# A change to a kernel

A Trainium2 kernel in Tile for eight cores. Each change is traced through the code before it is run; then its result is given, and at the end why.

## The kernel

This version passes the check below. Lines that stand in the diff are not repeated here, as marked.

~~~python
import numpy as np
import concourse.bass as bass
import concourse.tile as tile
from concourse import mybir
from concourse.kernels.custom_comms.mesh import tile_mesh_allgather_device
F = mybir.dt.float32
B = mybir.dt.bfloat16
H = mybir.dt.float16
I32 = mybir.dt.int32
ACT = mybir.ActivationFunctionType
OP = mybir.AluOpType
AX = mybir.AxisListType
EPS = 1e-5
WINDOW = 125
CAP = 64
NS = 7 * CAP
RT8 = float(np.sqrt(8.0))
def input_shard_spec():
    return {"L0_attn_x": (None, ("core_a", "core_b", "hbm"), None)}
def _consts():
    import ml_dtypes
    i = np.arange(128)
    ident = np.eye(128)
    ustrict = (i[:, None] < i[None, :]).astype(np.float64)
    rm = np.zeros((128, 128))
    for e in range(128):
        j = e % 8
        if j < 4:
            rm[e + 4, e] = -1.0
        else:
            rm[e - 4, e] = 1.0
    own = ((i[None, :] - i[:, None] >= 0) & (i[None, :] - i[:, None] < WINDOW)).astype(np.float64)
    prev = ((i[None, :] + 128 - i[:, None]) < WINDOW).astype(np.float64)
    hd = i // 8
    before = (hd // 4) * 4 + (hd % 4 + 3) % 4
    bdrot = (hd[:, None] == before[None, :]).astype(np.float64)
    c1 = np.concatenate([ident, ustrict], 1).astype(ml_dtypes.bfloat16)
# ... lines 38 to 44 stand in the diff
        t = np.arange(256) + c * 256
        f = t[None, :] * inv[i % 4][:, None]
        tab[c, :, 0:256] = np.cos(f)
        tab[c, :, 256:512] = np.sin(f)
        tab[c, :, 512:640] = prev * (1.0 if c > 0 else 0.0)
        tab[c, :, 640:642] = 1.0 if c > 0 else 0.0
    return c1, c2, cf, tab.astype(np.float16)
class K:
    pass
# ... lines 54 to 65 stand in the diff
    def __call__(self, out, lhsT, rhs, stop=False):
        self.nc.tensor.matmul(out, lhsT=lhsT, rhs=rhs, start=self.start, stop=stop, skip_group_check=True)
        self.start = False
def moe(k, src, last, hooks, warm):
    nc, tc, wp, pp, dp = k.nc, k.tc, k.wp, k.pp, k.dp
    sfx = "_m2" if last else "_m1"
# ... lines 72 to 113 stand in the diff
    warm(5 if last else 2)
    sl = dp.tile([128, 2, 8], F, name="sl" + sfx)
# ... lines 116 to 184 stand in the diff
    tok = (lambda b: slice(b, None, 2)) if last else (lambda b: slice(b * 128, (b + 1) * 128))
    y = dp.tile([128, 4, 128], B, name="y" + sfx)
    ps = dp.tile([128, 4], F, name="psl" + sfx)
    pq = pp.tile([128, 4], F, name="pq", tag="b")
    yp = pp.tile([128, 4, 128], F, name="yp", tag="b")
    acc = pp.tile([128, 2, 128], F, name="acc", tag="b")
    add = Acc(nc)
# ... lines 192 to 210 stand in the diff
                o = (i * 4 + c) * CAP
                nc.tensor.matmul(yp[i * CAP:(i + 1) * CAP, g, :], lhsT=hts[g][:, o:o + CAP], rhs=k.Wd[:, 2 * g + i, c, :], start=(c == 0), stop=(c == 3))
    def eY(g):
        w = NE[g] * CAP
        nc.scalar.activation(y[0:w, g, :], yp[0:w, g, :], ACT.Copy, scale=ps[0:w, g:g + 1])
    def eC(g):
        w = NE[g] * CAP
        for b in range(2):
# ... lines 219 to 225 stand in the diff
            ww = min(128, NS - 128 * gg)
            nc.tensor.matmul(pq[0:ww, gg:gg + 1], lhsT=P[:, b, gg * 128:gg * 128 + ww], rhs=ph[:, b:b + 1], start=(b == 0), stop=(b == 1))
# ... lines 228 to 234 stand in the diff
            add(acc[:, b, :], hs[:, c, tok(b)], k.Wd_s[:, c, :])
    if last:
        for b in range(2):
            for q in range(2):
                add(acc[64 * q:64 * q + 64, b, :], k.ident_f[:, b::2], src[:, q, :])
    else:
# ... lines 241 to 254 stand in the diff
    eC(1)
    eD(2)
    eS(3)
    eY(2)
    eC(2)
    hook("late")
    eD(3)
    eY(3)
    eC(3)
    return acc
def attention(k, x1, hooks):
    nc, tc, wp, pp, dp = k.nc, k.tc, k.wp, k.pp, k.dp
    warm = Warm(k)
    st = dp.tile([128, 2, 6], F, name="sta")
    mv = dp.tile([128, 2, 2], F, name="mva")
    for b in range(2):
        nc.vector.bn_stats(st[:, b, :], x1[:, b, :])
    for b in range(2):
        nc.vector.bn_aggr(mv[:, b, :], st[:, b, :])
    r1 = dp.tile([128, 2], F, name="r1")
    r12 = dp.tile([128, 2], F, name="r12")
    rsqrt(k, r12[:], mv[:, :, 1], EPS * EPS / (1.0 + EPS))
    rsqrt(k, r1[:], mv[:, :, 1], EPS)
    x1s = dp.tile([128, 2, 128], F, name="x1s")
    nc.vector.tensor_copy(x1s[:], x1[:])
    hooks["weights"]()
    warm(2)
    hooks["ffn"]()
    warm(3)
    zh = dp.tile([128, 2, 128], B, name="zh")
    zhp = pp.tile([128, 256], B, name="zhp", tag="b")
    hT = dp.tile([128, 256], B, name="hT")
    for b in range(2):
        nc.vector.tensor_scalar(zh[:, b, :], x1[:, b, :], mv[:, b, 0:1], r12[:, b:b + 1], OP.subtract, OP.mult)
        nc.tensor.transpose(zhp[:, b * 128:(b + 1) * 128], zh[:, b, :], k.ident)
        warm(2)
    nc.vector.tensor_scalar(hT[:], zhp[:], k.vec[:, 0:1], k.vec[:, 1:2], OP.mult, OP.add)
    zr = dp.tile([128, 2, 128], F, name="zr")
    raw = pp.tile([128, 2, 256], F, name="raw", tag="b")
    rot = pp.tile([128, 2, 256], F, name="rot", tag="b")
    for t, i in ((rot, 1), (raw, 0)):
        nc.tensor.matmul(t[:, 0, :], lhsT=k.wkT[:, i * 128:i * 128 + 128], rhs=hT[:], start=True, stop=True)
        nc.tensor.matmul(t[:, 1, :], lhsT=k.wqT[:, i * 128:i * 128 + 128], rhs=hT[:], start=True, stop=True)
    vp = pp.tile([128, 2, 128], F, name="vp", tag="b")
    for b in range(2):
        nc.tensor.matmul(vp[:, b, :], lhsT=hT[:, b * 128:(b + 1) * 128], rhs=k.wvT[:], start=True, stop=True)
    hx = k.hx
    sq = dp.tile([128, 2, 256], B, name="sq")
    trot = dp.tile([128, 2, 256], B, name="trot")
    traw = dp.tile([128, 2, 256], B, name="traw")
    kqr = dp.tile([128, 2, 256], B, name="kqr")
    kr, qr = kqr[:, 0, :], kqr[:, 1, :]
    kmx = dp.tile([128, 2], F, name="kmx")
    kq = dp.tile([128, 2], F, name="kq")
    cos = k.tab[:, 0:256].unsqueeze(1).broadcast_to([128, 2, 256])
# ... lines 310 to 393 stand in the diff
    st2 = dp.tile([128, 2, 6], F, name="st2")
    mv2 = dp.tile([128, 2, 2], F, name="mv2")
    rb = dp.tile([128, 2], F, name="rb")
    zb = dp.tile([128, 2, 128], B, name="zb")
    fps, fos = {}, {}
    xbT = dp.tile([128, 2, 128], F, name="xbT")
    def t1(qb):
        op = ops[qb]
        nc.vector.reciprocal(rd[:, qb, :], op[:, :, 8])
        nc.vector.tensor_tensor(o[:, qb, :].rearrange("p (h d) -> p h d", d=8), op[:, :, 0:8], rd[:, qb, :].unsqueeze(2).broadcast_to([128, 16, 8]), OP.mult)
        oTp = pp.tile([128, 128], B, name="oTp", tag="b")
        nc.tensor.transpose(oTp[:], o[:, qb, :], k.ident)
        return oTp
    def t2(qb, oTp):
        nc.vector.tensor_copy(oT[:, qb, :], oTp[:])
        ao = pp.tile([128, 128], F, name="ao", tag="b")
        nc.tensor.matmul(ao[:], lhsT=oT[:, qb, :], rhs=k.woT[:], start=True, stop=True)
        return ao
    def t3(qb, ao):
        nc.vector.tensor_tensor(b1[:, qb, :], ao[:], zr[:, qb, :], OP.add)
        nc.vector.bn_stats(st2[:, qb, :], b1[:, qb, :])
        nc.vector.bn_aggr(mv2[:, qb, :], st2[:, qb, :])
        rsqrt(k, rb[:, qb:qb + 1], mv2[:, qb, 1:2], EPS)
        nc.gpsimd.tensor_tensor(xb[:, qb, :], x1s[:, qb, :], b1[:, qb, :], OP.add)
    def t4(qb):
        nc.vector.tensor_scalar(zb[:, qb, :], b1[:, qb, :], mv2[:, qb, 0:1], rb[:, qb:qb + 1], OP.subtract, OP.mult)
        zbp = pp.tile([128, 128], B, name="zbp", tag="b")
        nc.tensor.transpose(zbp[:], zb[:, qb, :], k.ident)
        fp = fps[qb] = pp.tile([128, 4, 128], F, name="fp", tag="b")
        fadd = fps[qb, 0] = Acc(nc)
        for c in range(4):
            fadd(fp[:, c, :], k.b1row[0:1, c::4], k.ones[0:1, :])
        return zbp
    def t5(qb, zbp):
        nc.vector.tensor_scalar(h2T[:, qb, :], zbp[:], k.vec[:, 2:3], k.vec[:, 3:4], OP.mult, OP.add)
        for c in range(4):
            fps[qb, 0](fps[qb][:, c, :], k.w1T[:, c, :], h2T[:, qb, :], stop=True)
    def t6(qb):
# ... lines 432 to 486 stand in the diff
    k.L = pp.tile([128, 2, 8], F, name="L2", tag="b")
    def f1(qb):
        fo = fos[qb] = pp.tile([128, 128], F, name="fo", tag="b")
        nc.tensor.matmul(fo[:], lhsT=k.ones[0:1, :], rhs=k.b2s[0:1, :], start=True, stop=False)
        nc.tensor.matmul(k.L[:, qb, :], lhsT=xbT[:, qb, :], rhs=k.Wr_c[:], start=True, stop=False)
        nc.tensor.matmul(k.L[:, qb, :], lhsT=k.ones[0:1, :], rhs=k.b2r[0:1, :], start=False, stop=False)
        for c in range(4):
            nc.tensor.matmul(k.L[:, qb, :], lhsT=fT[:, qb, c, :], rhs=k.w2r[:, c, :], start=False, stop=(c == 3))
# ... lines 495 to 512 stand in the diff
    out = outs[0]
    k = K()
    k.nc, k.tc = nc, tc
    i_ = {n.replace("L0_attn_", "").replace("L0_ffn_", ""): v[:] for n, v in ins.items()}
    c1, c2, cf, tab = _consts()
    c1_d = nc.inline_tensor(c1, name="cst_1")
    c2_d = nc.inline_tensor(c2, name="cst_2")
    cf_d = nc.inline_tensor(cf, name="cst_f")
    tab_d = nc.inline_tensor(tab, name="cst_tab")
    with tc.sbuf_pool(name="w", bufs=1) as wp, tc.sbuf_pool(name="d", bufs=1) as dp, tc.psum_pool(name="ps", bufs=1) as pp0, \
            tc.manual_schedule(engines={nc.tensor.engine, nc.vector.engine, nc.scalar.engine, nc.gpsimd.engine}):
# ... lines 524 to 530 stand in the diff
        c1t = wp.tile([128, 256], B, name="c1t")
        nc.scalar.dma_start(out=c1t[:], in_=c1_d[:])
        k.ident, k.ustrict = c1t[:, 0:128], c1t[:, 128:256]
        Wr = wp.tile([128, 8], B, name="Wr")
        nc.sync.dma_start(out=Wr[:], in_=i_["Wr"])
        k.Wu_s = wp.tile([128, 512], B, name="Wu_s")
        k.Wg_s = wp.tile([128, 512], B, name="Wg_s")
        k.Wd_s = wp.tile([128, 4, 128], B, name="Wd_s")
# ... lines 539 to 547 stand in the diff
        k.Wu = wp.tile([128, 7, 512], B, name="Wu")
        k.Wg = wp.tile([128, 7, 512], B, name="Wg")
        k.Wd = wp.tile([128, 7, 4, 128], B, name="Wd")
        k.tab = wp.tile([128, 642], H, name="tab")
        c2t = wp.tile([128, 512], B, name="c2t")
        k.rm2, k.own, k.prev, k.bdrot = c2t[:, 0:128], c2t[:, 128:256], c2t[:, 256:384], c2t[:, 384:512]
        wsm = {n: wp.tile([128, 128], B, name=n + "_sb") for n in ("wk", "wq", "wv", "wo")}
        w1s = wp.tile([128, 4, 128], B, name="w1s")
# ... lines 556 to 568 stand in the diff
        pid = nc.sync.partition_id()
        nc.sync.dma_start(out=k.tab[:], in_=tab_d[bass.ds(pid, 1), :, :].rearrange("a p f -> (a p) f"))
        nc.sync.dma_start(out=wsm["wo"][:], in_=i_["wo"])
        nc.sync.dma_start(out=w2s[:], in_=i_["w2"])
        nc.sync.dma_start(out=w1s[:], in_=i_["w1"].rearrange("(p c) d -> p c d", c=4))
        gpid = nc.gpsimd.partition_id()
        k.hslot = nc.gpsimd.snap((gpid + 7) % 8)
        k.ones = wp.tile([128, 128], B, name="ones")
        nc.vector.memset(k.ones[:], 1.0)
        k.wsrc = wp.tile([128, 256], B, name="wsrc")
        nc.vector.memset(k.wsrc[:], 1.0)
        k.mhalf = wp.tile([128, 2], F, name="mhalf")
        nc.vector.memset(k.mhalf[:], -0.5)
        mcol = wp.tile([128, 128], B, name="mcol")
        nc.vector.memset(mcol[:], 1.0 / 128.0)
        k.base = wp.tile([1, 2, 8], B, name="base")
        for e in range(8):
# ... lines 586 to 591 stand in the diff
        k.Wr_hi = wp.tile([128, 8], B, name="Wr_hi")
        k.Wr_lo = wp.tile([128, 8], B, name="Wr_lo")
        k.ident_f = wp.tile([128, 128], F, name="ident_f")
        k.vec = wp.tile([128, 6], F, name="vec")
        k.wkT = wp.tile([128, 256], B, name="wkT")
        k.wqT = wp.tile([128, 256], B, name="wqT")
        k.wvT = wp.tile([128, 128], B, name="wvT")
        k.woT = wp.tile([128, 128], B, name="woT")
        k.w1T = wp.tile([128, 4, 128], B, name="w1T")
        k.w2T = wp.tile([128, 4, 128], B, name="w2T")
        k.w2r = wp.tile([128, 4, 8], B, name="w2r")
        k.b2s = wp.tile([1, 128], B, name="b2s")
        k.hx = wp.tile([128, 386], B, name="hx")
        k.every = wp.tile([128, 8, 386], B, name="every_h")
        k.hflag = wp.tile([128, 1], F, name="hflag")
        k.b2r = wp.tile([1, 8], B, name="b2rb")
        b2cs = wp.tile([128, 1], F, name="b2cs")
        w2x = wp.tile([128, 512], B, name="w2x")
        wos = wp.tile([128, 128], B, name="wos")
        def router():
# ... lines 612 to 623 stand in the diff
            nc.vector.tensor_copy(k.vec[:], vp_[:])
            nc.vector.tensor_scalar(k.vec[:, 0:1], k.vec[:, 0:1], float((1.0 + EPS) ** -0.5), None, OP.mult)
            nc.gpsimd.tensor_copy(k.ident_f[:], k.ident)
            nc.gpsimd.memset(k.hx[:, 256:258], 0.0)
            nc.gpsimd.tensor_copy(k.hx[:, 258:386], xt[:, 1, :])
            nc.gpsimd.tensor_tensor(k.b2s[:], br[:, 0, :], br[:, 1, :], OP.mult)
        def weights():
            for n, dst in (("wk", k.wkT), ("wq", k.wqT)):
                t = pp.tile([128, 256], F, name="wtp", tag="b")
                nc.tensor.matmul(t[:, 0:128], lhsT=wsm[n][:], rhs=k.ident, start=True, stop=True)
                nc.tensor.matmul(t[:, 128:256], lhsT=wsm[n][:], rhs=k.rm2, start=True, stop=True)
                nc.scalar.copy(dst[:], t[:])
            t = pp.tile([128, 128], B, name="wtp2", tag="b")
            nc.tensor.transpose(t[:], wsm["wv"][:], k.ident)
            nc.scalar.copy(k.wvT[:], t[:])
# ... lines 639 to 645 stand in the diff
                nc.tensor.transpose(t[:, c, :], w2x[:, c::4], k.ident)
            nc.scalar.copy(k.w2T[:], t[:])
            t = pp.tile([128, 4, 128], B, name="wtp3", tag="b")
            for c in range(4):
                nc.tensor.transpose(t[:, c, :], w1s[:, c, :], k.ident)
            nc.scalar.copy(k.w1T[:], t[:])
# ... lines 652 to 657 stand in the diff
                nc.tensor.matmul(t[:, c, :], lhsT=w2x[:, c::4], rhs=k.Wr_lo[:], start=False, stop=True)
            b2c = pp.tile([128, 1], F, name="b2c", tag="b")
            nc.tensor.matmul(b2c[:], lhsT=k.b2s[0:1, :], rhs=k.ones[0:1, 0:1], start=True, stop=True)
            nc.vector.tensor_copy(k.w2r[:], t[:, 0:4, :])
            nc.vector.tensor_copy(b2cs[:], b2c[:])
# ... lines 663 to 672 stand in the diff
        every = wp.tile([128, 8, 256], B, name="every")
        tile_mesh_allgather_device(tc, every[:], xo[:].rearrange("p b d -> p (b d)"), "R p f -> S p R f", replica_groups=[list(range(8))])
        nc.sync.dma_start(out=out[0].rearrange("(r p b) d -> p r (b d)", p=128, b=2), in_=every[:])
~~~

## The check

Each version is built for the chip and then run in the instruction-level simulator with its race detector on. The run must end, and the outputs must be finite and agree with the reference within bounds. A version can fail by a data race, a semaphore race, a deadlock, NaN or inf, wrong values, a read of memory that it has not written, or a refusal by the build. The simulator fills memory that was never written with NaN and refuses most reads of bytes that still belong to an earlier tile. Tile gives a tile its slot at its first write; tiles of one tag take their slots in the order in which the code first writes them, while other ready work may be reordered; a deadlock over slots is found when the kernel is built.

## Change 1, to the kernel above

~~~diff
--- before.py
+++ after.py
@@ -38,7 +38,9 @@
     c2 = np.concatenate([rm, own, prev, bdrot], 1).astype(ml_dtypes.bfloat16)
     qm = ((i[:, None] % 32) // 8 == np.arange(4)[None, :]).astype(np.float64)
     even = (qm[:, 0] + qm[:, 2])[:, None]
-    cf = np.concatenate([i[:, None], qm, even, 1.0 - even], 1).astype(np.float32)
+    c0, n0 = 75.0 * RT8 / 8.0, -1.02 / 8.0
+    odd = 1.0 - even
+    cf = np.concatenate([i[:, None], qm, even, odd, c0 * even, c0 * odd, n0 * even, n0 * odd, 0 * even + 1e-12], 1).astype(np.float32)
     inv = 1.0 / 10000.0 ** (np.arange(0, 8, 2) / 8.0)
     tab = np.zeros((8, 128, 642), np.float64)
     for c in range(8):
@@ -54,12 +56,17 @@
 def rsqrt(k, out, v, eps):
     k.nc.vector.tensor_scalar(out, v, eps, None, OP.add)
     k.nc.gpsimd.tensor_tensor(out, out, k.mhalf[:, 0:out.shape[1]], OP.pow)
+def early_stats(k, src):
+    nc = k.nc
+    nc.vector.bn_stats(k.st[:, 1, :], src[:, 1, :])
+    nc.vector.bn_aggr(k.mv[:, 1, :], k.st[:, 1, :])
+    rsqrt(k, k.r[:, 1:2], k.mv[:, 1, 1:2], EPS)
 class Warm:
     def __init__(self, k):
-        self.k, self.t = k, k.pp.tile([128, 2, 512], F, name="warm", tag="a")
+        self.k, self.t = k, k.pp.tile([128, 512], F, name="warm", tag="a")
     def __call__(self, n):
         for _ in range(n):
-            self.k.nc.tensor.matmul(self.t[:, 0, 0:256], lhsT=self.k.ones[:], rhs=self.k.wsrc[:], start=True, stop=True)
+            self.k.nc.tensor.matmul(self.t[:, 0:256], lhsT=self.k.ones[:], rhs=self.k.wsrc[:], start=True, stop=True)
 class Acc:
     def __init__(self, nc):
         self.nc, self.start = nc, True
@@ -72,42 +79,43 @@
     def hook(n):
         if n in hooks:
             hooks[n]()
-    st = dp.tile([128, 2, 6], F, name="st" + sfx)
-    mv = dp.tile([128, 2, 2], F, name="mv" + sfx)
-    r = dp.tile([128, 2], F, name="r" + sfx)
+    st, mv, r = k.st, k.mv, k.r
     z = dp.tile([128, 2, 128], B, name="z" + sfx)
     m = dp.tile([128, 2], F, name="m" + sfx)
     mb = m[:].unsqueeze(2).broadcast_to([128, 2, 8])
     oh = dp.tile([128, 2, 8], B, name="oh" + sfx)
-    def stats():
-        for b in (1, 0):
-            nc.vector.bn_stats(st[:, b, :], src[:, b, :])
-        for b in (1, 0):
-            nc.vector.bn_aggr(mv[:, b, :], st[:, b, :])
-        rsqrt(k, r[:], mv[:, :, 1], EPS)
+    def stats(b):
+        nc.vector.bn_stats(st[:, b, :], src[:, b, :])
+        nc.vector.bn_aggr(mv[:, b, :], st[:, b, :])
     def onehot():
         nc.vector.reduce_max(m[:], L[:], axis=AX.X)
         nc.vector.tensor_tensor(oh[:], L[:], mb, OP.is_ge)
+    def zb(b):
+        nc.vector.tensor_scalar(z[:, b, :], src[:, b, :], mv[:, b, 0:1], r[:, b:b + 1], OP.subtract, OP.mult)
+        nc.tensor.transpose(zp[:, b * 128:(b + 1) * 128], z[:, b, :], k.ident)
+    zp = pp.tile([128, 256], B, name="zp", tag="b")
     R = pp.tile([128, 2, 8], F, name="R", tag="b")
     nc.tensor.matmul(R[:], lhsT=k.ones[0:1, :], rhs=k.base[0:1, 0:2, :], start=True, stop=False)
     if last:
         L = k.L
         onehot()
-        stats()
+        nc.vector.bn_stats(st[:, 0, :], src[:, 0, :])
     else:
         tp = pp.tile([128, 256], B, name="tpb", tag="b")
         xT = dp.tile([128, 256], B, name="xTb")
         for b in range(2):
             nc.tensor.transpose(tp[:, b * 128:(b + 1) * 128], src[:, b, :], k.ident)
-        warm(3)
-        stats()
+        warm(2)
+        stats(0)
+        stats(1)
+        rsqrt(k, r[:], mv[:, :, 1], EPS)
         hook("router")
         nc.vector.tensor_copy(xT[:], tp[:])
         L = pp.tile([128, 2, 8], F, name="L", tag="b")
         for b in range(2):
             nc.tensor.matmul(L[:, b, :], lhsT=xT[:, b * 128:(b + 1) * 128], rhs=k.Wr_hi[:], start=True, stop=False)
             nc.tensor.matmul(L[:, b, :], lhsT=xT[:, b * 128:(b + 1) * 128], rhs=k.Wr_lo[:], start=False, stop=True)
-        warm(3)
+        warm(2)
         onehot()
     nc.tensor.matmul(R[:], lhsT=k.ustrict, rhs=oh[:], start=False, stop=False)
     nc.tensor.matmul(R[:, 1, :], lhsT=k.ones[:], rhs=oh[:, 0, :], start=False, stop=True)
@@ -116,69 +124,73 @@
     slot = dp.tile([128, 2], F, name="slot" + sfx)
     ta = dp.tile([128, 2, 8], F, name="ta" + sfx)
     tb = dp.tile([128, 2, 8], F, name="tb" + sfx)
-    nc.vector.tensor_tensor(ta[:], mb, L[:], OP.subtract)
-    if not last:
-        nc.vector.tensor_scalar(z[:, 0, :], src[:, 0, :], mv[:, 0, 0:1], r[:, 0:1], OP.subtract, OP.mult)
-    nc.vector.tensor_tensor(sl[:], oh[:], R[:], OP.mult)
-    if not last:
-        nc.vector.tensor_scalar(z[:, 1, :], src[:, 1, :], mv[:, 1, 0:1], r[:, 1:2], OP.subtract, OP.mult)
-    nc.vector.tensor_reduce(slot[:], sl[:], axis=AX.X, op=OP.add)
-    nc.gpsimd.tensor_tensor(ta[:], ta[:], r[:].unsqueeze(2).broadcast_to([128, 2, 8]), OP.mult)
     P = dp.tile([128, 2, NS], B, name="P" + sfx)
     slot_h = dp.tile([128, 2], H, name="sloth" + sfx)
-    zp = pp.tile([128, 256], B, name="zp", tag="b")
     zT = dp.tile([128, 256], B, name="zT" + sfx)
     srow = pp.tile([128, 256], F, name="srow", tag="b")
-    def zall():
+    xg = [pp.tile([128, w], F, name="xg", tag="b") for w in (4 * CAP, 3 * CAP)]
+    xs = dp.tile([128, NS], B, name="xs" + sfx)
+    def pm(lo, hi):
         for b in range(2):
-            if last:
-                nc.vector.tensor_scalar(z[:, b, :], src[:, b, :], mv[:, b, 0:1], r[:, b:b + 1], OP.subtract, OP.mult)
-            nc.tensor.transpose(zp[:, b * 128:(b + 1) * 128], z[:, b, :], k.ident)
-        nc.scalar.copy(zT[:], zp[:])
-        if not last:
-            warm(3)
-    if not last:
-        zall()
+            nc.vector.tensor_scalar(P[:, b, lo:hi], k.iota_h[:, lo:hi], slot[:, b:b + 1], None, OP.is_equal)
+    def gather(i):
+        lo, hi = ((0, 4 * CAP), (4 * CAP, NS))[i]
+        for b in range(2):
+            nc.tensor.matmul(xg[i][:], lhsT=z[:, b, :], rhs=P[:, b, lo:hi], start=(b == 0), stop=(b == 1))
+    if last:
+        nc.vector.tensor_tensor(sl[:], oh[:], R[:], OP.mult)
+        nc.vector.bn_aggr(mv[:, 0, :], st[:, 0, :])
+        nc.vector.tensor_reduce(slot[:], sl[:], axis=AX.X, op=OP.add)
+        rsqrt(k, r[:, 0:1], mv[:, 0, 1:2], EPS)
+        nc.vector.tensor_tensor(ta[:], mb, L[:], OP.subtract)
+        zb(1)
+        pm(0, 4 * CAP)
+        zb(0)
+        warm(1)
+    else:
+        zb(0)
+        nc.vector.tensor_tensor(sl[:], oh[:], R[:], OP.mult)
+        zb(1)
+        warm(2)
+        nc.vector.tensor_reduce(slot[:], sl[:], axis=AX.X, op=OP.add)
+        nc.vector.tensor_tensor(ta[:], mb, L[:], OP.subtract)
+        pm(0, 4 * CAP)
+    nc.scalar.copy(zT[:], zp[:])
+    gather(0)
+    pm(4 * CAP, NS)
+    gather(1)
+    nc.vector.tensor_copy(slot_h[:], slot[:])
+    nc.gpsimd.tensor_tensor(ta[:], ta[:], r[:].unsqueeze(2).broadcast_to([128, 2, 8]), OP.mult)
+    nc.scalar.copy(xs[:, 0:4 * CAP], xg[0][:])
     nc.scalar.activation(tb[:], ta[:], ACT.Tanh, scale=0.5)
-    nc.vector.tensor_scalar(P[:, 0, :], k.iota_h[:], slot[:, 0:1], None, OP.is_equal)
-    nc.vector.tensor_scalar(P[:, 1, :], k.iota_h[:], slot[:, 1:2], None, OP.is_equal)
-    if last:
-        zall()
-    nc.vector.tensor_copy(slot_h[:], slot[:])
+    nc.vector.tensor_copy(xs[:, 4 * CAP:], xg[1][:])
     hs = dp.tile([128, 4, 256], B, name="hs" + sfx)
     tiles = {}
     def shA(cc):
-        a = tiles["s", cc] = pp.tile([128, 2, 512], F, name="a", tag="a")
-        for half, W in ((1, k.Wg_s), (0, k.Wu_s)):
+        ag, au = tiles["s", cc] = [pp.tile([128, 512], F, name="a", tag="a") for _ in range(2)]
+        for a, W in ((ag, k.Wg_s), (au, k.Wu_s)):
             for c in range(2):
-                nc.tensor.matmul(a[:, half, c * 256:(c + 1) * 256], lhsT=W[:, 2 * cc + c::4], rhs=zT[:], start=True, stop=True)
+                nc.tensor.matmul(a[:, c * 256:(c + 1) * 256], lhsT=W[:, 2 * cc + c::4], rhs=zT[:], start=True, stop=True)
     def shS(cc):
-        a = tiles["s", cc]
+        ag, au = tiles["s", cc]
         s = dp.tile([128, 512], B, name="s" + sfx, tag="s", bufs=3)
-        nc.scalar.activation(s[:], a[:, 1, :], ACT.Silu)
-        nc.vector.scalar_tensor_tensor(hs[:, 2 * cc:2 * cc + 2, :].rearrange("p c t -> p (c t)"), s[:], 0.5, a[:, 0, :], OP.mult, OP.mult)
-    xg = pp.tile([128, NS], F, name="xg", tag="b")
-    xs = dp.tile([128, NS], B, name="xs" + sfx)
-    for b in range(2):
-        nc.tensor.matmul(xg[:], lhsT=z[:, b, :], rhs=P[:, b, :], start=(b == 0), stop=(b == 1))
+        nc.scalar.activation(s[:], ag[:], ACT.Silu)
+        nc.vector.scalar_tensor_tensor(hs[:, 2 * cc:2 * cc + 2, :].rearrange("p c t -> p (c t)"), s[:], 0.5, au[:], OP.mult, OP.mult)
     shA(0)
-    nc.scalar.copy(xs[:, 0:4 * CAP], xg[:, 0:4 * CAP])
-    nc.vector.tensor_copy(xs[:, 4 * CAP:], xg[:, 4 * CAP:])
     nc.gpsimd.tensor_scalar(ta[:], tb[:], 1.0, None, OP.add)
     nc.gpsimd.tensor_scalar(tb[:], tb[:], -1.0, 1.0, OP.mult, OP.add)
     nc.vector.reciprocal(ta[:], ta[:])
     nc.gpsimd.tensor_tensor(ta[:], ta[:], tb[:], OP.mult)
-    p = dp.tile([128, 2], F, name="p" + sfx)
-    nc.vector.tensor_reduce(p[:], ta[:], axis=AX.X, op=OP.add)
-    ph = dp.tile([128, 2], H, name="ph" + sfx)
-    with nc.allow_low_precision(reason="weight of a bf16 operand"):
-        nc.vector.reciprocal(ph[:], p[:])
-    hook("small")
     shS(0)
     shA(1)
     for b in range(2):
         nc.tensor.matmul(srow[:, b * 128:(b + 1) * 128], lhsT=slot_h[:, b:b + 1].broadcast_to([128, 128]), rhs=k.ident, start=True, stop=True)
+    p = dp.tile([128, 2], F, name="p" + sfx)
+    nc.vector.tensor_reduce(p[:], ta[:], axis=AX.X, op=OP.add)
     shS(1)
+    ph = dp.tile([128, 2], H, name="ph" + sfx)
+    with nc.allow_low_precision(reason="weight of a bf16 operand"):
+        nc.vector.reciprocal(ph[:], p[:])
     srow_h = dp.tile([128, 256], H, name="srowh" + sfx)
     nc.vector.tensor_copy(srow_h[:], srow[:])
     PT = dp.tile([128, 4, 256], B, name="PT" + sfx)
@@ -192,19 +204,19 @@
     hts = {}
     NE = (2, 2, 2, 1)
     def eA(g):
-        a = tiles["e", g] = pp.tile([128, 2, 512], F, name="a", tag="a")
-        for half, W in ((1, k.Wg), (0, k.Wu)):
+        ag, au = tiles["e", g] = [pp.tile([128, 512], F, name="a", tag="a") for _ in range(2)]
+        for a, W in ((ag, k.Wg), (au, k.Wu)):
             for i in range(NE[g]):
                 e = 2 * g + i
                 for c in range(4):
                     o = (i * 4 + c) * CAP
-                    nc.tensor.matmul(a[:, half, o:o + CAP], lhsT=W[:, e, c::4], rhs=xs[:, e * CAP:(e + 1) * CAP], start=True, stop=True)
+                    nc.tensor.matmul(a[:, o:o + CAP], lhsT=W[:, e, c::4], rhs=xs[:, e * CAP:(e + 1) * CAP], start=True, stop=True)
     def eS(g):
-        a, w = tiles["e", g], NE[g] * CAP
+        (ag, au), w = tiles["e", g], NE[g] * CAP
         s = dp.tile([128, 512], B, name="s" + sfx, tag="s", bufs=3)
-        nc.scalar.activation(s[:, 0:4 * w], a[:, 1, 0:4 * w], ACT.Silu)
+        nc.scalar.activation(s[:, 0:4 * w], ag[:, 0:4 * w], ACT.Silu)
         h = hts[g] = dp.tile([128, 512], B, name="h" + sfx, tag="h", bufs=3)
-        nc.vector.tensor_tensor(h[:, 0:4 * w], s[:, 0:4 * w], a[:, 0, 0:4 * w], OP.mult)
+        nc.vector.tensor_tensor(h[:, 0:4 * w], s[:, 0:4 * w], au[:, 0:4 * w], OP.mult)
     def eD(g):
         for i in range(NE[g]):
             for c in range(4):
@@ -219,7 +231,8 @@
             add(acc[:, b, :], PT[0:w, g, tok(b)], y[0:w, g, :], stop=(g == 3))
     def ePT(g):
         w = NE[g] * CAP
-        nc.vector.tensor_scalar(PT[0:w, g, :], srow_h[0:w, :], float(g * 128), k.iota_p[0:w, 0:1], OP.subtract, OP.is_equal)
+        eng = nc.gpsimd if g else nc.vector
+        eng.tensor_scalar(PT[0:w, g, :], srow_h[0:w, :], float(g * 128), k.iota_p[0:w, 0:1], OP.subtract, OP.is_equal)
     eA(0)
     for gg in range(4):
         for b in range(2):
@@ -228,7 +241,8 @@
     eS(0)
     nc.vector.tensor_copy(ps[:, 0:3], pq[:, 0:3])
     nc.vector.tensor_copy(ps[0:64, 3:4], pq[0:64, 3:4])
-    ePT(0)
+    for g in range(4):
+        ePT(g)
     eA(1)
     for b in range(2):
         for c in range(4):
@@ -241,14 +255,11 @@
         add(acc[:], k.ident, src[:])
     eD(0)
     eS(1)
-    ePT(1)
     eY(0)
     eA(2)
     eD(1)
     eC(0)
     eS(2)
-    ePT(2)
-    ePT(3)
     eY(1)
     eA(3)
     hook("prep")
@@ -310,84 +321,78 @@
     sin = k.tab[:, 256:512].unsqueeze(1).broadcast_to([128, 2, 256])
     nc.vector.tensor_tensor(trot[:], rot[:], sin, OP.mult)
     nc.scalar.activation(sq[:], raw[:], ACT.Square)
+    nc.vector.tensor_copy(k.hflag[:], k.tab[:, 640:641])
     knqn = pp.tile([128, 2, 2, 128], F, name="knqn", tag="b")
     kn, qn = knqn[:, 0], knqn[:, 1]
     nc.tensor.matmul(knqn[:], lhsT=k.bdrot, rhs=sq[:], start=True, stop=True)
     warm(6)
     nc.scalar.copy(hx[:, 128:256], vp[:, 1, :])
     nc.vector.tensor_tensor(traw[:], raw[:], cos, OP.mult)
-    nc.vector.reduce_max(kmx[:], kn, axis=AX.X)
-    nc.vector.tensor_tensor(kq[:, 1:2], kmx[:, 0:1], kmx[:, 1:2], OP.max)
+    nc.vector.reduce_max(kq[:, 1:2], kn.rearrange("p a b -> p (a b)"), axis=AX.X)
     km = dp.tile([128, 4, 3, 128], B, name="km")
     va = dp.tile([128, 3, 16, 9], B, name="va")
     nc.gpsimd.memset(va[:, :, :, 8:9], 1.0)
     qm = dp.tile([128, 2, 2, 128], B, name="qm")
     bnd = dp.tile([128, 2, 128], F, name="bnd")
-    nm = dp.tile([128, 2, 128], B, name="nm")
     def shift_a(qb):
-        nc.vector.tensor_scalar(bnd[:, qb, :], qn[:, qb, :], kq[:, qb:qb + 1], 1e-12, OP.mult, OP.add)
-        nc.scalar.activation(bnd[:, qb, :], bnd[:, qb, :], ACT.Ln)
+        nc.scalar.activation(bnd[:, qb, :], qn[:, qb, :], ACT.Ln, scale=kq[:, qb:qb + 1], bias=k.tiny[:, 0:1])
         nc.scalar.activation(bnd[:, qb, :], bnd[:, qb, :], ACT.Exp, scale=0.5)
-    def shift_b(qb):
-        for q, mk in ((0, k.meven), (1, k.modd)):
-            nc.gpsimd.tensor_scalar(qm[:, qb, q, :], qr[:, qb * 128:qb * 128 + 128], mk, None, OP.mult)
+    def shift_b(qb, q, eng):
+        eng.tensor_scalar(qm[:, qb, q, :], qr[:, qb * 128:qb * 128 + 128], (k.meven, k.modd)[q], (k.codd, k.ceven)[q], OP.mult, OP.add)
     def shift_c(qb):
-        nc.vector.tensor_scalar(nm[:, qb, :], bnd[:, qb, :], -1.02 / 8.0, 75.0 * RT8 / 8.0, OP.mult, OP.add)
-        for q, mk in ((0, k.modd), (1, k.meven)):
-            nc.vector.scalar_tensor_tensor(qm[:, qb, q, :], nm[:, qb, :], mk, qm[:, qb, q, :], OP.mult, OP.add)
+        for q, mk in ((0, k.nodd), (1, k.neven)):
+            nc.vector.scalar_tensor_tensor(qm[:, qb, q, :], bnd[:, qb, :], mk, qm[:, qb, q, :], OP.mult, OP.add)
     kr2 = kr.rearrange("p (b t) -> p b t", b=2)
     def qmk(j):
         j = j % 4
         return k.qmask[:, j:j + 1]
     shift_a(1)
-    nc.vector.tensor_tensor(kqr[:], traw[:], trot[:], OP.add)
-    shift_b(1)
-    shift_b(0)
-    nc.scalar.copy(hx[:, 0:128], kr[:, 128:256])
-    nc.scalar.copy(hx[:, 256:257], kmx[:, 1:2])
+    nc.vector.tensor_tensor(qr, traw[:, 1, :], trot[:, 1, :], OP.add)
+    nc.vector.tensor_tensor(kr, traw[:, 0, :], trot[:, 0, :], OP.add)
+    shift_b(1, 0, nc.gpsimd)
+    shift_b(1, 1, nc.vector)
+    nc.vector.tensor_scalar(km[:, 0, 1:3, :], kr2, qmk(0), qmk(1), OP.mult, OP.add)
+    nc.scalar.activation(km[:, 2, 1:3, :], kr2, ACT.Identity, bias=qmk(3), scale=qmk(2))
+    nc.vector.tensor_scalar(km[:, 1, 1:3, :], kr2, qmk(1), qmk(2), OP.mult, OP.add)
+    nc.scalar.activation(km[:, 3, 1:3, :], kr2, ACT.Identity, bias=qmk(0), scale=qmk(3))
+    shift_c(1)
+    nc.vector.reduce_max(kmx[:], kn, axis=AX.X)
+    nc.gpsimd.tensor_copy(hx[:, 0:128], kr[:, 128:256])
+    nc.vector.tensor_copy(hx[:, 256:257], kmx[:, 1:2])
+    nc.vector.tensor_copy(va[:, 1:3, :, 0:8], vp[:].rearrange("p b (h d) -> p b h d", d=8))
     tile_mesh_allgather_device(tc, k.every[:], hx[:], "R p f -> S p R f", replica_groups=[list(range(8))])
-    for j in (2, 3):
-        nc.scalar.activation(km[:, j, 1:3, :], kr2, ACT.Identity, bias=qmk(j + 1), scale=qmk(j))
-    for j in (0, 1):
-        nc.vector.tensor_scalar(km[:, j, 1:3, :], kr2, qmk(j), qmk(j + 1), OP.mult, OP.add)
-    shift_c(1)
-    nc.vector.tensor_copy(va[:, 1:3, :, 0:8], vp[:].rearrange("p b (h d) -> p b h d", d=8))
-    for b in range(2):
+    halo = lambda a, b: k.every[:, bass.ds(k.hslot, 1), a:b].rearrange("p a f -> p (a f)")
+    nc.gpsimd.tensor_tensor(kq[:, 0:1], halo(256, 257), k.hflag[:], OP.mult)
+    for j in range(4):
+        nc.gpsimd.tensor_scalar(km[:, j, 0, :], halo(0, 128), qmk(j), qmk(j + 1), OP.mult, OP.add)
+    nc.gpsimd.tensor_copy(va[:, 0, :, 0:8], halo(128, 256).rearrange("p (h d) -> p h d", d=8))
+    for b in (1, 0):
         nc.gpsimd.tensor_scalar(zr[:, b, :], x1s[:, b, :], mv[:, b, 0:1], r1[:, b:b + 1], OP.subtract, OP.mult)
-    halo = lambda a, b: k.every[:, bass.ds(k.hslot, 1), a:b].rearrange("p a f -> p (a f)")
-    def halo_pool():
-        for j in range(4):
-            nc.gpsimd.tensor_scalar(km[:, j, 0, :], halo(0, 128), qmk(j), qmk(j + 1), OP.mult, OP.add)
-        nc.gpsimd.tensor_copy(va[:, 0, :, 0:8], halo(128, 256).rearrange("p (h d) -> p h d", d=8))
-        nc.gpsimd.tensor_tensor(kq[:, 0:1], halo(256, 257), k.hflag[:], OP.mult)
-    halo_pool()
     b1 = dp.tile([128, 2, 128], F, name="bb1")
     xb = dp.tile([128, 2, 128], F, name="xb")
     h2T = dp.tile([128, 2, 128], B, name="h2T")
-    chunks = [(1, 1, 0), (1, 1, 1), (1, 2, 0), (1, 2, 1), (0, 1, 0), (0, 1, 1), (0, 0, 0), (0, 0, 1)]
+    chunks = [(qb, kb, g) for qb, kb in ((1, 1), (1, 2), (0, 1), (0, 0)) for g in range(4)]
     sc, Pt, ops, opa = {}, {}, {}, {}
     def cS(c):
-        qb, kb, gh = chunks[c]
-        s = sc[c] = pp.tile([128, 2, 512], F, name="s", tag="a")
-        for gi in range(2):
-            g = gh * 2 + gi
-            for j in range(4):
-                nc.tensor.matmul(s[:, gi, j * 128:(j + 1) * 128], lhsT=km[32 * g:32 * g + 32, j, kb, :],
-                                 rhs=qm[32 * g:32 * g + 32, qb, j % 2, :], start=True, stop=True)
+        qb, kb, g = chunks[c]
+        s = sc[c] = pp.tile([128, 512], F, name="s", tag="a")
+        for j in range(4):
+            nc.tensor.matmul(s[:, j * 128:(j + 1) * 128], lhsT=km[32 * g:32 * g + 32, j, kb, :],
+                             rhs=qm[32 * g:32 * g + 32, qb, j % 2, :], start=True, stop=True)
     def cE(c):
-        P = Pt[c] = dp.tile([128, 8, 128], B, name="Pa", tag="Pa", bufs=4)
-        nc.scalar.activation(P[:].rearrange("p h q -> p (h q)"), sc[c][:].rearrange("p a b -> p (a b)"), ACT.Exp, scale=1.0 / RT8)
+        P = Pt[c] = dp.tile([128, 4, 128], B, name="Pa", tag="Pa", bufs=6)
+        nc.scalar.activation(P[:].rearrange("p h q -> p (h q)"), sc[c][:], ACT.Exp, scale=1.0 / RT8)
     def cM(c):
-        qb, kb, gh = chunks[c]
+        qb, kb, g = chunks[c]
         mask = k.own if kb == qb + 1 else (k.tab[:, 512:640] if qb == 0 else k.prev)
-        nc.vector.tensor_tensor(Pt[c][:], Pt[c][:], mask.unsqueeze(1).broadcast_to([128, 8, 128]), OP.mult)
+        nc.vector.tensor_tensor(Pt[c][:], Pt[c][:], mask.unsqueeze(1).broadcast_to([128, 4, 128]), OP.mult)
     def cV(c):
-        qb, kb, gh = chunks[c]
+        qb, kb, g = chunks[c]
         if qb not in ops:
             ops[qb] = pp.tile([128, 16, 9], F, name="op", tag="b")
             opa[qb] = Acc(nc)
-        for h in range(8):
-            opa[qb](ops[qb][:, gh * 8 + h, :], Pt[c][:, h, :], va[:, kb, gh * 8 + h, :], stop=(c % 4 >= 2))
+        for h in range(4):
+            opa[qb](ops[qb][:, g * 4 + h, :], Pt[c][:, h, :], va[:, kb, g * 4 + h, :], stop=(c % 8 >= 4))
     rd = dp.tile([128, 2, 16], F, name="rd")
     o = dp.tile([128, 2, 128], B, name="o")
     oT = dp.tile([128, 2, 128], B, name="oT")
@@ -432,55 +437,48 @@
         xbp = pp.tile([128, 128], F, name="xbp", tag="b")
         nc.tensor.transpose(xbp[:], xb[:, qb, :], k.ident_f[:])
         nc.vector.tensor_copy(xbT[:, qb, :], xbp[:])
-    warm(4)
-    cS(0)
-    cS(1)
-    cE(0)
-    cM(0)
-    cE(1)
-    cS(2)
-    cV(0)
-    cM(1)
-    cE(2)
-    cS(3)
-    cV(1)
-    nc.vector.tensor_tensor(kq[:, 0:1], kq[:, 0:1], kmx[:, 0:1], OP.max)
-    shift_a(0)
-    cM(2)
-    cE(3)
-    shift_c(0)
-    cS(4)
-    cV(2)
-    cM(3)
-    cS(5)
-    cV(3)
-    cE(4)
-    oTp = t1(1)
-    cM(4)
-    cE(5)
-    cS(6)
-    ao = t2(1, oTp)
-    cV(4)
-    cM(5)
-    t3(1, ao)
-    cE(6)
-    cS(7)
-    cV(5)
-    cM(6)
-    cE(7)
+    warm(3)
+    for c in range(3):
+        cS(c)
+    st_ = {}
+    def step(c):
+        if c == 2:
+            nc.vector.tensor_tensor(kq[:, 0:1], kq[:, 0:1], kmx[:, 0:1], OP.max)
+            for q in range(2):
+                shift_b(0, q, nc.vector)
+        elif c == 3:
+            shift_a(0)
+        elif c == 4:
+            shift_c(0)
+        elif c == 6:
+            hooks["router2"]()
+        elif c == 9:
+            st_["oTp"] = t1(1)
+        elif c == 10:
+            st_["ao"] = t2(1, st_["oTp"])
+        elif c == 11:
+            t3(1, st_["ao"])
+        elif c == 13:
+            st_["zbp"] = t4(1)
+        elif c == 14:
+            t5(1, st_["zbp"])
+    for c in range(16):
+        cE(c)
+        cM(c)
+        if c + 3 < 16:
+            cS(c + 3)
+        if c:
+            cV(c - 1)
+        step(c)
     nc.scalar.preload_act_table(ACT.Gelu)
-    zbp = t4(1)
+    cV(15)
     warm = Warm(k)
-    cV(6)
-    cM(7)
-    t5(1, zbp)
-    cV(7)
     oTp = t1(0)
+    warm(1)
+    ao = t2(0, oTp)
     warm(2)
-    ao = t2(0, oTp)
+    t3(0, ao)
     t6(1)
-    warm(3)
-    t3(0, ao)
     fT = dp.tile([128, 2, 4, 128], B, name="fT")
     nc.scalar.activation(fT[:, 1], fps[1][:], ACT.Gelu)
     x2 = dp.tile([128, 2, 128], F, name="x2")
@@ -495,18 +493,17 @@
         for c in range(4):
             nc.tensor.matmul(fo[:], lhsT=fT[:, qb, c, :], rhs=k.w2T[:, c, :], start=False, stop=(c == 3))
     f1(1)
-    warm(2)
     zbp = t4(0)
     nc.vector.tensor_tensor(x2[:, 1, :], fos[1][:], xb[:, 1, :], OP.add)
-    warm(2)
     t5(0, zbp)
     t6(0)
-    warm(4)
+    warm(2)
     nc.scalar.activation(fT[:, 0], fps[0][:], ACT.Gelu)
     nc.scalar.preload_act_table(ACT.Silu)
+    k.pre(x2)
     f1(0)
     nc.vector.tensor_tensor(x2[:, 0, :], fos[0][:], xb[:, 0, :], OP.add)
-    warm(4)
+    warm(2)
     return x2, warm
 def kernel(tc, ins, outs):
     nc = tc.nc
@@ -524,7 +521,7 @@
         k.wp, k.dp = wp, dp
         class PP:
             def tile(self, shape, dt, name, tag):
-                return pp0.tile(shape, dt, name=name, tag=tag, bufs=2 if tag == "a" else 4)
+                return pp0.tile(shape, dt, name=name, tag=tag, bufs=4)
         k.pp = pp = PP()
         xt = wp.tile([128, 2, 128], B, name="xt")
         nc.sync.dma_start(out=xt[:], in_=i_["x"][0].rearrange("(b p) d -> p b d", p=128))
@@ -539,9 +536,10 @@
         nc.scalar.dma_start(out=k.Wg_s[:], in_=i_["Wg_s"])
         nc.sync.dma_start(out=k.Wu_s[:], in_=i_["Wu_s"])
         nc.scalar.preload_act_table(ACT.Silu)
-        cft = wp.tile([128, 7], F, name="cft")
+        cft = wp.tile([128, 12], F, name="cft")
         nc.gpsimd.dma_start(out=cft[:], in_=cf_d[:])
         k.iota_p, k.qmask, k.meven, k.modd = cft[:, 0:1], cft[:, 1:5], cft[:, 5:6], cft[:, 6:7]
+        k.ceven, k.codd, k.neven, k.nodd, k.tiny = (cft[:, 7 + j:8 + j] for j in range(5))
         vrow = wp.tile([6, 128], B, name="vrow")
         k.b1row = wp.tile([1, 512], B, name="b1row")
         br = wp.tile([1, 2, 128], B, name="br")
@@ -556,13 +554,23 @@
         w2s = wp.tile([128, 512], B, name="w2s")
         def load_experts(lo, hi):
             nc.sync.dma_start(out=k.Wg[:, lo:hi, :], in_=i_["Wg"][lo:hi].rearrange("e p f -> p e f"))
+            small()
             nc.sync.dma_start(out=k.Wu[:, lo:hi, :], in_=i_["Wu"][lo:hi].rearrange("e p f -> p e f"))
+            small()
             nc.sync.dma_start(out=k.Wd[:, lo:hi, :, :], in_=i_["Wd"][lo:hi].rearrange("e (p c) d -> p e c d", c=4))
+        smalls = [(vrow[j:j + 1, :], n) for j, n in enumerate(["norm1_w", "norm1_b", "norm2_w", "norm2_b", "ls1", "ls2"])]
+        smalls += [(k.b1row[:], "b1"), (br[:, 0, :], "b2"), (br[:, 1, :], "ls2")]
+        def small():
+            if smalls:
+                dst, n = smalls.pop(0)
+                nc.sync.dma_start(out=dst, in_=i_[n].unsqueeze(0))
         load_experts(0, 2)
         nc.sync.dma_start(out=k.Wd_s[:], in_=i_["Wd_s"].rearrange("(p c) d -> p c d", c=4))
         load_experts(2, 4)
         load_experts(4, 6)
         load_experts(6, 7)
+        while smalls:
+            small()
         nc.sync.dma_start(out=c2t[:], in_=c2_d[:])
         for n in ("wk", "wq", "wv"):
             nc.sync.dma_start(out=wsm[n][:], in_=i_[n])
@@ -586,6 +594,8 @@
             nc.vector.memset(k.base[:, :, e:e + 1], float(CAP * e) if e < 7 else 16384.0)
         k.iota_h = wp.tile([128, NS], H, name="iota_h")
         nc.gpsimd.iota(k.iota_h[:], pattern=[[1, NS]], base=0, channel_multiplier=0, allow_small_or_imprecise_dtypes=True)
+        warm = Warm(k)
+        warm(8)
         wm = pp.tile([128, 8], F, name="wm", tag="b")
         nc.tensor.matmul(wm[:], lhsT=mcol[:], rhs=Wr[:], start=True, stop=True)
         k.Wr_c = wp.tile([128, 8], F, name="Wr_c")
@@ -612,12 +622,6 @@
             nc.vector.tensor_tensor(k.Wr_c[:], Wr[:], wm[:], OP.subtract)
             nc.vector.tensor_copy(k.Wr_hi[:], k.Wr_c[:])
             nc.vector.tensor_tensor(k.Wr_lo[:], k.Wr_c[:], k.Wr_hi[:], OP.subtract)
-        def small():
-            for j, n in enumerate(["norm1_w", "norm1_b", "norm2_w", "norm2_b", "ls1", "ls2"]):
-                nc.gpsimd.dma_start(out=vrow[j:j + 1, :], in_=i_[n].unsqueeze(0))
-            nc.gpsimd.dma_start(out=k.b1row[:], in_=i_["b1"].unsqueeze(0))
-            nc.gpsimd.dma_start(out=br[:, 0, :], in_=i_["b2"].unsqueeze(0))
-            nc.gpsimd.dma_start(out=br[:, 1, :], in_=i_["ls2"].unsqueeze(0))
         def prep():
             vp_ = pp.tile([128, 6], B, name="vecp", tag="b")
             nc.tensor.transpose(vp_[:], vrow[:], k.ident[0:6, 0:6])
@@ -639,7 +643,6 @@
             nc.scalar.preload_act_table_set("natural_log_exp_and_others")
             nc.vector.tensor_scalar(w2x[:], w2s[:], k.vec[:, 5:6], None, OP.mult)
             nc.vector.tensor_scalar(wos[:], wsm["wo"][:], k.vec[:, 4:5], None, OP.mult)
-            nc.vector.tensor_copy(k.hflag[:], k.tab[:, 640:641])
         def ffn():
             t = pp.tile([128, 4, 128], B, name="wtp4", tag="b")
             for c in range(4):
@@ -652,6 +655,7 @@
             t = pp.tile([128, 128], B, name="wtp5", tag="b")
             nc.tensor.transpose(t[:], wos[:], k.ident)
             nc.scalar.copy(k.woT[:], t[:])
+        def router2():
             t = pp.tile([128, 6, 8], F, name="w2rp", tag="b")
             for c in range(4):
                 nc.tensor.matmul(t[:, c, :], lhsT=w2x[:, c::4], rhs=k.Wr_hi[:], start=True, stop=False)
@@ -663,10 +667,17 @@
             b2p = pp.tile([1, 8], F, name="b2p", tag="b")
             nc.tensor.matmul(b2p[:], lhsT=b2cs[:], rhs=k.Wr_c[:], start=True, stop=True)
             nc.vector.tensor_copy(k.b2r[:], b2p[:])
-        warm = Warm(k)
-        warm(10)
-        x1 = moe(k, xt, False, {"router": router, "small": small, "prep": prep}, warm)
-        x2, warm = attention(k, x1, {"weights": weights, "ffn": ffn})
+        def ln_tiles(sfx):
+            k.st = dp.tile([128, 2, 6], F, name="st" + sfx)
+            k.mv = dp.tile([128, 2, 2], F, name="mv" + sfx)
+            k.r = dp.tile([128, 2], F, name="r" + sfx)
+        def pre(x2):
+            ln_tiles("_m2")
+            early_stats(k, x2)
+        k.pre = pre
+        ln_tiles("_m1")
+        x1 = moe(k, xt, False, {"router": router, "prep": prep}, warm)
+        x2, warm = attention(k, x1, {"weights": weights, "ffn": ffn, "router2": router2})
         acc = moe(k, x2, True, {}, warm)
         xo = dp.tile([128, 2, 128], B, name="xob")
         nc.vector.tensor_copy(xo[:], acc[:])
~~~

### Trace

1. Hunks in order.
- `cf` gains five columns, and `cft` becomes [128, 12].
- `early_stats` is new; the warm tile shrinks to one bank of tag "a".
- MoE head: `st, mv, r` come from `k`; `zp`, `R`, `L` and two `xg` tiles use tag "b"; `P` is built in two ranges.
- `shA`/`eA` take two one-bank "a" tiles each instead of one two-bank tile.
- `ePT(1..3)` moves to GpSimd and earlier.
- Attention: the `kq` reduction, `shift_a/b/c`, halo order, 16 chunks with 4 "a" slots and 6 `Pa` slots.
- `router2` leaves `ffn`; `k.pre` is new.
- The nine small loads move from `nc.gpsimd` to `nc.sync`.

2. Constants. The concatenation has 1 + 4 + 1 + 1 + 2 + 2 + 1 = 12 columns, matching `cft`. From `cft[:, 7 + j:8 + j]`: 7 `ceven`, 8 `codd`, 9 `neven`, 10 `nodd`, 11 `tiny`; the concatenation has c0·even, c0·odd, n0·even, n0·odd, 1e-12. The names match.

3. PSUM size. `bufs=4` for both tags, one bank per tile: `a` [128,512] F is 2048 bytes, `knqn` 2·2·128·4 = 2048, `xg` at most 1024. That makes 4 + 4 = 8 banks.

4. Tag "a", MoE. Warm holds one slot until its last matmul, and nothing reads it afterwards. `shA(0)` takes 2. `shS(0)` is coded before `shA(1)`, which takes 2; with warm done, 4 suffice. `eA(0)` follows `shS(1)`; `eA(1)` follows `eS(0)`, `eA(2)` follows `eS(1)`, `eA(3)` follows `eS(2)`. At most two pairs live at once.

5. Tag "a", attention. `warm(3)` is the last use of that Warm object, then `cS(0..2)` take 3 slots. At c=0, `cE(0)` and `cM(0)` precede `cS(3)`; the warm slot or chunk 0's slot serves. At c=7, chunks 8 and 9 are live and `cS(10)` takes a free slot. At c=12, `cS(15)` is the last. Each `cE` comes first on ScalarE and depends on no later PE instruction, so no cycle. `Pa`: `cV(c-1)` follows `cE(c)`, so about two of six are live.

6. Do different row tiles write one bank in `cS`? Each chunk has a single `g`, so all four matmuls of a tile use partitions 32g..32g+31 and one bank. Neighbouring chunks use other slots. The Trainium skill says that writes from different row tiles into one bank collide; here each row tile has its own bank, and slot reuse waits on the `cE` read.

7. Tag "b", first MoE. First writes: `wm`, `R`, `tpb` (3). `router` reads `wm`, `xT` reads `tpb`, then `L`, then `zp` at `zb(0)`: R, L, zp live. `sl` reads R, `ta` reads L, `zT` reads zp, and none needs a later PE instruction. `xg[0]`, `xg[1]` follow; their copies free them before `srow`. Then pq, acc, yp as before.

8. Tag "b", attention. rot, raw, vp, knqn are 4; zhp was freed by `hT`. trot, traw and `va` free rot, raw and vp. `op` for qb=1 comes at c=1 beside knqn. knqn is last read by `shift_a(0)` at c=3. At c=6 `router2` uses w2rp, b2c, b2p beside op1: 4. At c=9 `cV(8)` opens op0, `t1(1)` opens oTp, and op1 dies. At c=13: op0, zbp, fp1. After the loop: oTp, ao, xbp with fp1. `f1(1)`: fo1, L2, then `t4(0)` adds zbp and fp0, exactly 4; Gelu freed fp1 first. `t6(0)` needs a slot: the x2 add frees fo1 and `t5` frees zbp. No shortage.

9. Second MoE: is `r[:, 1:2]` written in time? `k.pre(x2)` follows `x2[:, 1, :]`, calls `ln_tiles("_m2")` and writes st, mv, r column 1. `moe` then binds the same tiles by `st, mv, r = k.st, k.mv, k.r`. Block 0 gets bn_stats, bn_aggr and `rsqrt(k, r[:, 0:1], ...)` before `zb(0)`; the `ta` product over the whole `r` comes later. All four writes precede their reads.

10. Split gather. `pm(0, 256)` precedes `gather(0)` and `pm(256, 448)` precedes `gather(1)`; widths are 256 and 192, and `xs` receives 0:256 and 256:448. `z` has both blocks before `gather(0)` in both branches. `slot_h` and `ph` precede srow and pq.
- Queue cycle? ACT does zT, xs, tanh; DVE does slot_h, xs, reciprocal; Pool does the `ta` product, add and `tb`. Tanh waits for the Pool product, the reciprocal for the Pool add. No edge points backward.

11. `ePT` on GpSimd: `PT`, `srow_h` and `iota_p` are all SBUF, so the rule that GpSimd has no PSUM access holds. The two-op form with an immediate and a [P,1] scalar is a simple elementwise operation; no printed line refuses `is_equal` there.

12. Shift algebra. Before: qm0 = qr·meven + (c0 + n0·bnd)·modd. Now `shift_b(.,0)` gives qr·meven + c0·odd, and `shift_c` adds bnd·`nodd`. For q=1: `modd`, `ceven`, then `neven`. The same.
- bf16 turns 26.517 into 26.5; does that hurt? The offset is one value per query and head for every key, so softmax cancels it; in the exponent it moves 8·0.017/2.83, about 0.05.

13. `kq`. Column 1 is the max over the flattened 256 of `kn`, equal to the old max of two. `ACT.Ln` with scale `kq` and bias `tiny` computes ln(kq·qn + 1e-12), as the two old instructions did. Column 0 is written by Pool after the gather, maxed with `kmx` at c=2, read at c=3. `kmx` is written before `hx[:, 256:257]`. `hflag` is now copied before that Pool read.
- knqn is read by ScalarE and VectorE; Tile orders same-bank pairs.

14. Late block-0 queries: `shift_b(0)` at c=2, `shift_a(0)` c=3, `shift_c(0)` c=4; `cS(8)` is coded at c=5. `cS(12)`, the first chunk that reads the halo keys, is at c=9, long after the Pool halo writes. DVE waits at c=2 on Pool and the allgather; `hx` is fully written before the gather call, so no cycle. `stop=(c % 8 >= 4)` marks the second key block; one start per op tile.

15. Small loads: 9 entries, 2 pops in each of 4 calls, then the while loop takes the ninth. `small` and `smalls` exist before the first call. `prep` reads `vrow` and `br` later. Question: would HWDGE have to cast? The Trainium skill ties casting to GpSimd. The input dtypes are not printed; x and every weight matrix already reach bf16 tiles over sync, which suggests one dtype, though no line proves it for the norm vectors and biases.

16. `router2` at c=6 reads `w2x`, `Wr_hi`, `Wr_lo`, `b2s`, all written earlier, and writes `w2r`, `b2r` before `f1`. `Warm(k)` before `wm` follows the memsets of `ones` and `wsrc`.

17. Weighing. No fault follows from the printed lines. The riskiest new access is the column-wise norm state of the second MoE, closed by `k.pre(x2)` before `f1(0)` and the block-0 `rsqrt` before `zb(0)`; the tightest resource is tag "b" at `t4(0)`, with exactly four tiles. The residual doubt is the dtype of the small loads and GpSimd's `is_equal`. The forecast is a pass.

Verdict before the run: it passes the check (chance of passing: 84 in 100).

### Result

The version passed the check.

## Why change 1 passed

A near version produced NaN or inf:

~~~text
concourse.bass_interp.WorkerFailure: Worker process crashed during simulation: 1 (exit code 1), 2 (exit code 1), 3 (exit code 1), 4 (exit code 1), 5 (exit code 1), 6 (exit code 1), 7 (exit code 1), 8 (exit code 1)
Worker 1 raised bass_rust.NonfiniteError: dt.float32@s_689_set:[[512, 128], [1, 512]]_acted has 4618 nonfinite elements, 7.0465087890625%
(The other workers' errors are in this exception's `raised`, and on stderr.)
~~~

From that version to this one:

~~~diff
--- before.py
+++ after.py
@@ -439,15 +439,15 @@
         nc.vector.tensor_copy(xbT[:, qb, :], xbp[:])
     warm(3)
-    for c in range(4):
+    for c in range(3):
         cS(c)
     st_ = {}
     def step(c):
-        if c == 3:
+        if c == 2:
             nc.vector.tensor_tensor(kq[:, 0:1], kq[:, 0:1], kmx[:, 0:1], OP.max)
             for q in range(2):
                 shift_b(0, q, nc.vector)
+        elif c == 3:
+            shift_a(0)
         elif c == 4:
-            shift_a(0)
-        elif c == 5:
             shift_c(0)
         elif c == 6:
@@ -466,6 +466,6 @@
         cE(c)
         cM(c)
-        if c + 4 < 16:
-            cS(c + 4)
+        if c + 3 < 16:
+            cS(c + 3)
         if c:
             cV(c - 1)
~~~

The tightest place is the order of block 0's score shift and its first score matmul. `shift_b` leaves qr in the rows of one head parity of `qm` and the constant c0 in the rows of the other. Only `shift_c` then adds the negative bound taken from `bnd`. Without it each exponent is 75 + s/RT8, since eight rows of c0 = 75·RT8/8 sum to 75·RT8. Float32 exp overflows above about 88.7, so a scaled score above about 13.7 gives inf.

Inside an iteration `cS` is coded before `step(c)`. Here `shift_c(0)` is coded at c=4, and `cS(c + 3)` first reaches chunk 8, the first with qb=0, at c=5.

In the near version `cS(c + 4)` coded chunk 8 at c=4 and chunk 9 at c=5, both before `shift_c(0)` in `step(5)`. `shift_b` had run at c=3, so the bytes were written, only unshifted. Tile keeps that coded order as a write after a read, so no race shows. The message fits: 4618 of 128·512 = 65536 elements of an `s` tile after its activation are nonfinite, 7.05 %. The tile is likely chunk 8 or 9; the message names no chunk.

Both edits are needed: with either one alone, chunk 8 still precedes `shift_c(0)`. That is reasoned from the code, not run. The deciding rule, coded order fixing which value is read, comes from the code and Tile's dependency tracking.

On a chip. No chip run of this version is shown, and a pass in the simulator leaves that open.

The trace in hindsight. The forecast was right. Step 14 decided it: "`shift_c(0)` c=4; `cS(8)` is coded at c=5" is exactly the order that the near version lacked. It did not say that a late shift would overflow the exponential; step 12 treated the offset only as something that softmax cancels. Step 17 named the norm state of the second MoE as the riskiest access, while the near failure lay in step 14's order.

One detail of step 15 is false: not every weight matrix arrives over sync, since `Wg_s` is loaded by `nc.scalar.dma_start`. The Trainium skill's page on DMA counts that queue as HWDGE too, so the step's inference is unchanged.

Step 15 rested on unprinted input dtypes, and step 11 on no printed refusal of `is_equal` on GpSimd. The pass settles both for the build and the simulator. It also settles for the build that the slots of steps 4, 5, 7 and 8 suffice.

To carry over. When a software-pipelined loop prefetches operands and a separate step function updates them in place, compute the iteration of the first prefetch that reads each block and check that the last update is coded earlier, counting the order inside the iteration. Where Tile keeps the coded order and the bytes were already written, an update coded too late gives no race, only the older value.
